# A change to a kernel

A Trainium2 kernel in raw Bass for eight cores. Each change is traced through the code before it is run; then its result is given, and at the end why.

## The inputs

From the reference program:

~~~python
kernel_name = 'mk_seq_preln_d1_jaxref_2048_43f538'
~~~

The reference program's inputs, by name, type and shape, before any split over the cores:

~~~text
L0_attn_x: float32 [4, 2048, 2048]
L0_attn_w_dq: float32 [2048, 768]
L0_attn_g_q: float32 [768]
L0_attn_w_uq: float32 [768, 3072]
L0_attn_w_dkv: float32 [2048, 512]
L0_attn_w_kr: float32 [2048, 64]
L0_attn_g_kv: float32 [512]
L0_attn_w_uk: float32 [512, 2048]
L0_attn_w_uv: float32 [512, 2048]
L0_attn_w_o: float32 [2048, 2048]
L0_ffn_wq_gate: int32 [5632, 2048]
L0_ffn_s_gate: float32 [5632]
L0_ffn_wq_up: int32 [5632, 2048]
L0_ffn_s_up: float32 [5632]
L0_ffn_wq_down: int32 [2048, 5632]
L0_ffn_s_down: float32 [2048]
~~~

## The kernel

This version passes the check below. Parts that the changes do not touch are left out, as marked.

~~~python
import math
import numpy as np
import ml_dtypes
import concourse.bass as bass
import concourse.mybir as mybir
from concourse.bass_utils import run_bass_kernel_spmd
F32 = mybir.dt.float32
BF16 = mybir.dt.bfloat16
I32 = mybir.dt.int32
AF = mybir.ActivationFunctionType
ALU = mybir.AluOpType
AX = mybir.AxisListType
S = 2048
DM = 2048
H = 16
NOPE = 128
RD = 64
VD = 128
QL = 768
KVL = 512
HID = 5632
NQ = 1024
# ... lines 23 to 35 left out
UNITS = 24
NU = H * UNITS
KRING = 3
LOOK = 2
LAG = 3
PRING = 6
ORDER = ((0, 0), (0, 1), (0, 2), (0, 3), (0, 4), (1, 0), (0, 5), (1, 1), (0, 6), (1, 2), (0, 7), (1, 3),
         (1, 8), (1, 9), (1, 10), (1, 11), (1, 4), (1, 12), (1, 5), (1, 13), (1, 6), (1, 14), (1, 7), (1, 15))
FIRST = (0, 5)
# ... lines 45 to 50 stand in the diff
C_MID = float(np.float32(2 * np.pi - C_HI))
C_LO = float(np.float64(2 * np.pi) - np.float64(C_HI) - np.float64(np.float32(C_MID)))
INV2PI = float(1.0 / (2 * np.pi))
LOG1E4_32 = float(np.log(10000.0) / 32.0)
class Count:
    def __init__(self, nc, name, table):
        self.guard = nc.semaphore(name)
        self.h = self.guard.__enter__()
        self.name, self.table, self.n = name, table, 0
    def up(self, *key, by=1):
        self.n += by
        self.table[(self.name,) + key] = self.n
        return self.h, by
    def dma(self, *key):
        return self.up(*key, by=16)
    def also(self, *key):
        self.table[(self.name,) + key] = self.n
    def at(self, *key):
        return self.h, self.table.get((self.name,) + key, 1)
    def now(self):
        return self.h, self.n
class Alloc:
# ... lines 73 to 83 left out
    def sb(self, name, shape, dt, side=None):
        return self.put(name, self.nc.sbuf_tensor("%s__%d" % (name, self.k), shape, dt, side=side))
    def ps(self, name, shape, dt=F32):
        return self.put(name, self.nc.psum_tensor("%s__%d" % (name, self.k), shape, dt))
    def free(self, *names):
        for name in sorted(names, key=lambda n: -self.order[n]):
            self.guards.pop(name).__exit__(None, None, None)
            self.order.pop(name)
class Mem:
    pass
def dram(nc):
# ... lines 95 to 97 left out
    d.x_own = inp("x_own", [NQ, DM])
    d.x_oth = inp("x_oth", [NQ, DM])
    d.pos = inp("pos", [128, NT])
    d.second = inp("second", [128, 1])
    d.w_kvr = inp("w_kvr", [128, 16, KVL + RD])
    d.w_cq = inp("w_cq", [128, 16, QL])
    d.g_q_b = inp("g_q_b", [128, QL])
    d.g_kv_b = inp("g_kv_b", [128, KVL])
# ... lines 106 to 108 left out
    d.w_uv = inp("w_uv", [128, 4, H * VD])
    d.w_o = inp("w_o", [H * VD, DM])
# ... lines 111 to 116 left out
    d.y_out = nc.dram_tensor("y", [NQ, DM], F32, kind="ExternalOutput").ap()
    d.x1_scr = nc.dram_tensor("x1_scr", [NQ, DM], F32, kind="Internal").ap()
    return d
def memory(nc):
    al, m = Alloc(nc), Mem()
    m.al = al
    sb, ps = al.sb, al.ps
    def at(name, shape, dt, kb):
        return nc.alloc_sbuf_tensor_at(name, shape, dt, offset=BASE + int(kb * 1024))
    m.iden = sb("iden", [128, 128], BF16)
    m.pick = sb("pick", [128, 255], BF16)
    m.mask = sb("mask", [128, 128], BF16)
    m.ones16 = sb("ones16", [64, 16], BF16)
    m.rec = [sb("rec%d" % i, [128, 2, 2], F32) for i in range(2)]
    m.epsln = sb("epsln", [128, 1], F32)
    m.epsrms = sb("epsrms", [128, 1], F32)
    m.sgate_c = sb("sgate_c", [128, NH], F32)
    m.sup_c = sb("sup_c", [128, NH], F32)
    m.pos = sb("pos", [128, NT], F32)
    m.second = sb("second", [128, 1], F32)
    m.invf = sb("invf", [128, 32], F32)
    m.invfr = sb("invfr", [128, 32], F32)
# ... lines 139 to 149 stand in the diff
    m.gq = at("gq", [128, QL], F32, 159)
    m.idif = at("idif", [128, 128], F32, 46)
    m.mdif = at("mdif", [128, 64], F32, 46.5)
    m.v = at("v", [128, H, 16, VD + 1], BF16, -0.5)
    m.wo_sb = at("wo_sb", [128, 16, DM], BF16, 0)
    m.kvT = at("kvT", [128, 4, S], BF16, 64)
    m.kpe = at("kpe", [65, S], BF16, 80)
    m.cqT = at("cqT", [128, 6, NQ], BF16, 84)
# ... lines 158 to 161 left out
    m.wuv = at("wuv", [128, 4, H * VD], BF16, 124)
    m.h = [at("h%d" % i, [128, DM], BF16, 164 + 4 * i) for i in range(2)]
    m.hT = [at("hT%d" % i, [128, 16, 128], BF16, 172 + 4 * i) for i in range(2)]
    m.gkv = at("gkv", [128, KVL], F32, 198)
    m.wkvr = at("wkvr", [128, 16, KVL + RD], BF16, 180)
    m.qa = at("qa", [128, 32, 32], F32, 152)
    m.qb = at("qb", [128, 32, 32], F32, 156)
    m.qr = [at("qr%d" % i, [128, H, 2, 32], BF16, 160 + 2 * i) for i in range(2)]
    m.qrs = [at("qrs%d" % i, [128, H, RD], BF16, 164 + 2 * i) for i in range(2)]
    m.qsq = [at("qsq%d" % i, [128, 512], BF16, 96 + 2 * i) for i in range(2)]
    m.q = at("q", [128, H, NQ], BF16, 136)
    m.qpe = at("qpe", [65, H, NQ], BF16, 168)
# ... lines 174 to 186 stand in the diff
    m.stg = [at("stg%d" % i, [128, 1024], I32, 168 + 4 * i) for i in range(STG)]
    m.b12 = at("b12", [128, 1024], BF16, 184)
    m.b21 = at("b21", [128, 1024], BF16, 186)
    m.wc = [at("wc%d" % i, [128, 1024], BF16, 188 + 2 * i if i < 2 else 156 + 2 * i if i < 6 else 180 + 2 * i if i < 10 else 64)
            for i in range(SLOTS)]
    m.c5 = [at("c5%d" % i, [128, 512], F32, 66 + 2 * i) for i in range(2)]
    m.c2 = at("c2", [128, 512], F32, 70)
    m.c1 = at("c1", [128, 512], F32, 72)
    m.c3 = at("c3", [128, 512], F32, 74)
    m.gate = at("gate", [128, 2, NQ], BF16, 76)
    m.act = [at("act%d" % i, [128, NQ], BF16, 2 * i if i < 32 else 136 + 2 * (i - 32)) for i in range(NH)]
# ... lines 198 to 201 left out
    m.ps_h = ps("ps_h", [128, 16, 128], BF16)
    m.ps_kv = ps("ps_kv", [128, 512])
    m.ps_v = [ps("ps_v%d" % i, [128, 512]) for i in range(2)]
    m.ps_cq = ps("ps_cq", [128, 1024])
    m.ps_t = ps("ps_t", [128, 8, 128], BF16)
    al.free("ps_t", "ps_cq", "ps_v1", "ps_v0", "ps_kv", "ps_h")
    m.ps_nq = ps("ps_nq", [128, 1024])
    m.ps_q = [ps("ps_q%d" % i, [128, 512]) for i in range(2)]
    m.ps_qp = ps("ps_qp", [128, 32, 32])
    m.ps_qt = ps("ps_qt", [64, 16, 128], BF16)
    al.free("ps_qt", "ps_qp")
    m.ps_q += [ps("ps_q%d" % i, [128, 512]) for i in (2, 3)]
    m.ps_k = [ps("ps_k%d" % i, [128, 512]) for i in range(2)]
    al.free("ps_k1", "ps_k0", "ps_q3", "ps_q2", "ps_q1", "ps_q0", "ps_nq")
    m.ps_s = [ps("ps_s%d" % i, [128, 512]) for i in range(3)]
    m.ps_f = ps("ps_f", [128, 512])
    m.ps_cx = [ps("ps_cx%d" % i, [128, 2, 512]) for i in range(2)]
    al.free("ps_cx1", "ps_cx0", "ps_f", "ps_s2", "ps_s1", "ps_s0")
    m.ps_o = [ps("ps_o%d" % i, [128, 512]) for i in range(6)]
    m.ps_t2 = ps("ps_t2", [128, 16, 128], BF16)
    al.free("ps_t2", *["ps_o%d" % i for i in range(6)])
    m.ps_m = [ps("ps_m%d" % i, [128, 512]) for i in range(8)]
    al.free(*["ps_m%d" % i for i in range(8)])
    m.ps_y = [ps("ps_y%d" % i, [128, 512]) for i in range(8)]
    return m
class Signals:
    def __init__(self, nc, table):
        self.every = []
        def c(name):
            self.every.append(Count(nc, name, table))
            return self.every[-1]
        self.pe, self.dve, self.act, self.pool = c("pe_done"), c("dve_done"), c("act_done"), c("pool_done")
        self.pos_in, self.gkv_in, self.small = c("pos_in"), c("gkv_in"), c("small_in")
        self.x_in = [c("x_in%d" % i) for i in range(6)]
# ... lines 236 to 257 left out
def head_of(u):
    return u // UNITS
def slot_of(u):
    return ORDER[u % UNITS][0]
def block_of(u):
    return ORDER[u % UNITS][1]
def first_of(u):
    return u % UNITS in FIRST
def last_of(u):
    return u % UNITS in LAST
def pass_of(u):
    return 2 * head_of(u) + slot_of(u)
def last_unit(p):
    return p // 2 * UNITS + LAST[p % 2]
# ... lines 272 to 277 left out
def key_step(i):
    return KEY_STEPS.index(i % UNITS) if head_of(i) < H - LOOK and i % UNITS in KEY_STEPS else None
def norm_step(i):
    return NORM_STEPS.index(i % UNITS) if head_of(i) < H - LOOK and i % UNITS in NORM_STEPS else None
def turn_step(i):
    if i % UNITS == TURN_STEPS[0]:
        return 2 * head_of(i)
    if i >= UNITS and i % UNITS == TURN_STEPS[1] - UNITS:
# ... lines 286 to 294 stand in the diff
    return {PEN: ("pe sums", n), KEYS: ("k", h, n), NORMS: ("k sums", h)}[kind]
def sync_program(e, d, m, s):
    def rows(n):
        src = d.x_oth if n < 8 else d.x_own
        e.dma_start(out=m.x[x_slot(n)][:, :], in_=src[(n % 8) * 128:(n % 8 + 1) * 128, :]).then_inc(*s.x_in[x_slot(n)].dma(n))
    rows(0)
    e.dma_start(out=m.pos[:, :], in_=d.pos).then_inc(*s.pos_in.dma("positions"))
    rows(1)
    e.dma_start(out=m.gkv[:, :], in_=d.g_kv_b).then_inc(*s.gkv_in.dma("g kv"))
    for n in range(2, NT):
        if 4 <= n < 8:
            e.wait_ge(*s.act.at("h", n - 4))
        elif n >= 10:
# ... lines 308 to 313 left out
    for h in range(H):
        e.wait_ge(*s.dve.at("bound", h))
        e.dma_start(out=m.qpe[64:65, h, :], in_=m.bnd[h:h + 1, :]).then_inc(*s.bound_in.dma(h))
    sync_second(e, d, m, s)
def gpsimd_program(e, d, m, s):
# ... lines 319 to 339 left out
    for t in range(8):
        b = t % 2
        e.wait_ge(*s.dve.at("q products", t))
        if t >= 2:
            e.wait_ge(*s.pe.at("q turned", t - 2))
            e.wait_ge(*s.act.at("q pe squares", t - 2))
        e.tensor_tensor(m.qr[b][:, :, 0, :], qa[:, :, 0, :], qb[:, :, 1, :], ALU.subtract).then_inc(*pool.up("q lower", t))
        e.tensor_tensor(m.qr[b][:, :, 1, :], qa[:, :, 1, :], qb[:, :, 0, :], ALU.add).then_inc(*pool.up("q rotated", t))
    def key_weights(g):
        e.dma_start(out=m.wuk[g % 2][:, :, :], in_=d.w_uk[g, :, :, :]).then_inc(*s.wuk_in[g % 2].dma(g))
    e.wait_ge(*s.pe.at("q pe", 7))
    key_weights(0)
    e.wait_ge(*s.act.at("h", 7))
# ... lines 353 to 362 stand in the diff
        h, a0 = head_of(i), start_of(i)
        if is_masked(i):
            z0 = a0 // 128 * 128
            e.wait_ge(*s.act.at("exp", i))
            e.tensor_tensor(m.p[:, i % PRING, z0:a0 + 64], m.p[:, i % PRING, z0:a0 + 64], m.mask[:, 64 + z0 - a0:128],
                            ALU.mult).then_inc(*pool.up("masked", i))
        if i % UNITS == 4:
# ... lines 370 to 377 left out
    out_rows(H - 2)
    out_rows(H - 1)
    gpsimd_second(e, d, m, s)
def tensor_program(t, d, m, s):
    pe = s.pe
    def turn(n):
# ... lines 384 to 389 left out
        for c in range(16):
            i = t.transpose(m.ps_h[:, c, :], m.h[n % 2][:, c * 128:(c + 1) * 128], m.iden[:, :])
            if c in (7, 15):
                i.then_inc(*pe.up("turned", n, c // 8))
    def project_kv(n):
# ... lines 395 to 398 left out
        for c in range(16):
            if n == 0 and c % 4 == 0:
                t.wait_ge(*s.wkvr_in[c // 4].at("kvr"))
            i = t.matmul(kv_bank(m, n)[:, :], m.hT[n % 2][:, c, :], m.wkvr[:, c, 0:KVL], start=(c == 0), stop=(c == 15))
        i.then_inc(*pe.up("kv", n))
    def project_rest(n):
# ... lines 405 to 415 left out
        for c in range(16):
            i = t.matmul(m.ps_cq[:, QL:QL + RD], hT[:, c, :], m.wkvr[:, c, KVL:KVL + RD], start=(c == 0), stop=(c == 15))
        i.then_inc(*pe.up("projected", n))
    def turn_kv(n):
# ... lines 420 to 423 left out
        elif n:
            t.wait_ge(*s.act.at("kvT", n - 1))
        for c in range(4):
            t.transpose(m.ps_t[:, c, :], m.kvn[n % 2][:, c * 128:(c + 1) * 128], m.iden[:, :])
        t.transpose(m.ps_t[0:64, 4, :], m.kvn[n % 2][:, KVL:KVL + RD], m.iden[:, :]).then_inc(*pe.up("kv turned", n))
    def turn_cq(n):
        t.wait_ge(*s.dve.at("cq", n))
        t.wait_ge(*s.dve.at("kvT", n))
        for c in range(6):
            i = t.transpose(m.ps_t[:, c, :], m.cqn[n % 2][:, c * 128:(c + 1) * 128], m.iden[:, :])
# ... lines 434 to 485 left out
    def turn_queries(n):
# ... lines 487 to 490 left out
        for h in range(H):
            i = t.transpose(m.ps_qt[:, h, :], rows[:, h, :], m.iden[:, :])
        i.then_inc(*pe.up("q turned", n))
    def query_half(h, n):
# ... lines 495 to 497 left out
            if h < 8:
                if h:
                    t.wait_ge(*(s.act if n else s.dve).at("q", j - 2))
                elif n:
                    t.wait_ge(*s.dve.at("v", 62))
            elif h < 10:
                if h == 8:
                    t.wait_ge(*(s.act if n else s.dve).at("q", j - 2))
                else:
                    t.wait_ge(*s.dve.at("q products", 7))
            else:
                t.wait_ge(*(s.act if n else s.dve).at("q", j - 4))
            for c in range(6):
                i = t.matmul(m.ps_q[n if h < 8 else j % 4][:, :], m.wq[1 + h // 8][:, c, (h % 8) * 128:(h % 8 + 1) * 128],
# ... lines 512 to 521 stand in the diff
            t.wait_ge(*s.wuk_in[g % 2].at(g))
        for c in range(4):
            i = t.matmul(out, m.wuk[g % 2][:, c, (h % 4) * 128:(h % 4 + 1) * 128], m.kvT[:, c, n * 512:(n + 1) * 512],
                         start=(c == 0), stop=(c == 3))
        i.then_inc(*pe.up("k", h, n))
    def key_norms(h, n, out, squares):
        t.wait_ge(*s.dve.at("k squares", h, n))
        r = 127 - 32 * n - h
        t.matmul(out, m.pick[:, r:r + 128], squares, start=(n == 0), stop=(n == 3)).then_inc(*pe.up("k norms", h, n))
    def first_task(j):
        kind, h, n = TASKS[j]
        out = m.ps_k[j % 2][:, :]
        if j >= 2:
            t.wait_ge(*s.dve.at(*task_event(j - 2)))
        else:
# ... lines 537 to 543 stand in the diff
            for k in range(4):
                key_norms(h, k, out, m.first_sq[k][:, :])
    for n in range(8):
        rotated_part(n)
        query_half(n, 0)
        query_half(n, 1)
        if n:
            query_norms(n - 1)
            turn_queries(n - 1)
    turn_queries(7)
    for h in range(8, H):
        j = 2 * (h - TASK_HEAD)
        query_half(h, 0)
# ... lines 557 to 568 stand in the diff
            h, sl, kc, a0 = head_of(i), slot_of(i), block_of(i), start_of(i)
            if i % UNITS == 0:
                t.wait_ge(*s.bound_in.at(h))
            if i >= 3:
                t.wait_ge(*s.act.at("exp", i - 3))
            t.matmul(m.ps_s[i % 3][:, a0:512], m.kno[h % KRING][:, kc * 128:(kc + 1) * 128],
                     m.q[:, h, sl * 512 + a0:(sl + 1) * 512], start=True, stop=False)
            t.matmul(m.ps_s[i % 3][:, a0:512], m.kpe[:, kc * 128:(kc + 1) * 128],
# ... lines 577 to 580 left out
        hk = head_of(i) + LOOK
        n = key_step(i)
        if n is not None:
            if n or hk > LOOK:
                t.wait_ge(*(s.dve.at("k", hk, n - 1) if n else s.dve.at("k sums", hk - 1)))
            project_keys(hk, n, m.ps_f[:, :])
        n = norm_step(i)
        if n is not None:
            if n == 0:
                t.wait_ge(*s.dve.at("k", hk, 3))
            key_norms(hk, n, m.ps_f[:, :], m.ksq[n][:, :])
        if i < LAG:
            continue
        u = i - LAG
        h, kc, a0, b = head_of(u), block_of(u), start_of(u), slot_of(u)
        t.wait_ge(*ready(s, u))
        if u == 0:
            t.wait_ge(*s.pool.at("column of ones"))
        if first_of(u):
            if pass_of(u) >= 2:
                t.wait_ge(*s.dve.at("ctx", pass_of(u) - 2))
            elif b:
                t.wait_ge(*s.dve.at("k sums", LOOK - 1))
        for j in range(a0 // 128, 4):
            i_mm = t.matmul(m.ps_cx[b][:, j // 2, j % 2 * (VD + 1):(j % 2 + 1) * (VD + 1)], m.p[:, u % PRING, j * 128:(j + 1) * 128],
                            m.v[:, h, kc, :], start=first_of(u) and j % 2 == 0, stop=last_of(u) and j == 3,
                            skip_group_check=True)
        i_mm.then_inc(*pe.up("values", u))
    tensor_second(t, d, m, s)
def turn_context(t, m, s, p):
    t.wait_ge(*s.dve.at("ctx rows", p))
    for j in range(4):
        c = 256 * (j // 2 * 4 + 3) + j % 2 * 128
        i = t.transpose(m.ps_cx[p % 2][:, :, :].rearrange("p b c -> p (b c)").bitcast(BF16)[:, c:c + 128],
                        m.cxn[p % 2][:, j * 128:(j + 1) * 128], m.iden[:, :])
    i.then_inc(*s.pe.up("ctx turned", p))
def vector_program(v, d, m, s):
# ... lines 618 to 620 left out
    v.memset(m.ones16[:, :], 1.0).then_inc(*dve.up("ones"))
    v.memset(m.mask[:, 0:64], 0.0).then_inc(*dve.up("mask zeros"))
    v.memset(m.pick[:, :], 0.0).then_inc(*dve.up("zeros"))
    v.memset(m.epsln[:, :], LN_EPS).then_inc(*dve.up("eps"))
    v.memset(m.epsrms[:, :], RMS_EPS).then_inc(*dve.up("eps"))
    v.memset(m.kpe[64:65, :], 1.0).then_inc(*dve.up("ones row"))
# ... lines 627 to 629 left out
    v.tensor_scalar(m.iden[:, :], m.idif[:, :], 0.0, None, ALU.is_equal).then_inc(*dve.up("identity"))
    v.wait_ge(*s.act.at("freq"))
    v.wait_ge(*s.pos_in.at("positions"))
    for n in range(NT):
        v.tensor_scalar(m.ta[:, n, :], m.invf[:, :], m.pos[:, n:n + 1], None, ALU.mult).then_inc(*dve.up("angle"))
    after()
    v.tensor_scalar(m.tk[:, :, :], m.ta[:, :, :], INV2PI, None, ALU.mult).then_inc(*dve.up("turns"))
# ... lines 637 to 640 left out
    for part in (C_HI, C_MID, C_LO):
        after()
        v.tensor_scalar(m.t1[:, :, :], m.tk[:, :, :], part, None, ALU.mult).then_inc(*dve.up("part"))
# ... lines 644 to 647 left out
    def stats(n):
        st = m.st[n % 3]
# ... lines 650 to 652 left out
        for j in range(4):
            v.bn_stats(st[:, 6 * j:6 * j + 6], m.x[x_slot(n)][:, j * 512:(j + 1) * 512]).then_inc(*dve.up("stats", n, j))
        after()
        v.bn_aggr(st[:, 24:26], st[:, 0:24]).then_inc(*dve.up("var", n))
        v.wait_ge(*s.act.at("dev", n))
        v.reciprocal(st[:, 27:28], st[:, 26:27]).then_inc(*dve.up("rdev", n))
        after()
        v.tensor_scalar(st[:, 28:29], st[:, 24:25], st[:, 27:28], -1.0, ALU.mult, ALU.mult).then_inc(*dve.up("shift", n))
# ... lines 661 to 665 left out
    def kv_rows(n):
# ... lines 667 to 672 left out
        v.scalar_tensor_tensor(m.kvn[n % 2][:, 0:KVL], kv_bank(m, n)[:, :], rs[:, 4:5], m.gkv[:, :],
                               ALU.mult, ALU.mult).then_inc(*dve.up("kv", n))
    def rotate_key(n):
        v.wait_ge(*(s.act.at("cq dev", n) if n >= 8 else s.pe.at("projected", n)))
        kr = m.ps_cq[:, QL:QL + RD].rearrange("p (two f) -> p two f", two=2)
        v.tensor_tensor(m.ra[:, 0:2, :], kr, m.cos[:, n, :].unsqueeze(1).to_broadcast([128, 2, 32]), ALU.mult).then_inc(*dve.up("k cos", n))
        v.tensor_tensor(m.ra[:, 2:4, :], kr, m.sin[:, n, :].unsqueeze(1).to_broadcast([128, 2, 32]), ALU.mult).then_inc(*dve.up("k sin", n))
        after()
        v.tensor_sub(m.kvn[n % 2][:, KVL:KVL + 32], m.ra[:, 0, :], m.ra[:, 3, :]).then_inc(*dve.up("k lower", n))
        v.tensor_add(m.kvn[n % 2][:, KVL + 32:KVL + 64], m.ra[:, 1, :], m.ra[:, 2, :]).then_inc(*dve.up("k rotated", n))
    def cq_rows(n):
# ... lines 684 to 688 left out
        v.scalar_tensor_tensor(m.cqn[n % 2][:, :], m.ps_cq[:, 0:QL], rs[:, 5:6], m.gq[:, :],
                               ALU.mult, ALU.mult).then_inc(*dve.up("cq", n))
# ... lines 691 to 704 left out
    v.tensor_scalar(m.tk[:, :, :], m.tk[:, :, :], 2.0, None, ALU.mult).then_inc(*dve.up("sine 2"))
    v.tensor_scalar(m.t2[:, :, :], m.t1[:, :, :], -2.0, 1.0, ALU.mult, ALU.add).then_inc(*dve.up("cosine 2"))
# ... lines 707 to 711 left out
    v.tensor_scalar(m.sin[:, :, :], m.t1[:, :, :], 2.0, None, ALU.mult).then_inc(*dve.up("sin"))
    v.tensor_scalar(m.cos[:, :, :], m.t2[:, :, :], -2.0, 1.0, ALU.mult, ALU.add).then_inc(*dve.up("cos"))
    for n in range(8):
# ... lines 715 to 720 left out
        if n == 7:
            v.wait_ge(*s.small.at("constants"))
            v.tensor_scalar(m.mask[64:128, 64:128], m.mdif[64:128, :], 0.0, m.second[64:128, 0:1], ALU.mult, ALU.add).then_inc(*dve.up("mask"))
# ... lines 724 to 750 left out
    def query_sums(n):
        v.wait_ge(*s.act.at("q pe squares", n))
        v.reduce_sum(m.qsf[:, n % 2, :], m.qrs[n % 2][:, :, :], AX.X).then_inc(*dve.up("q pe sums of", n))
        after()
        v.tensor_copy(m.qs[:, n, :], m.qsf[:, n % 2, :]).then_inc(*dve.up("q pe sums", n))
# ... lines 756 to 758 left out
    for n in range(8):
# ... lines 760 to 762 left out
        v.tensor_tensor(m.qa[:, :, :], m.ps_qp[:, :, :], m.cos[:, 8 + n, :].unsqueeze(1).to_broadcast([128, 32, 32]),
                        ALU.mult).then_inc(*dve.up("q cos", n))
        v.tensor_tensor(m.qb[:, :, :], m.ps_qp[:, :, :], m.sin[:, 8 + n, :].unsqueeze(1).to_broadcast([128, 32, 32]),
                        ALU.mult).then_inc(*dve.up("q products", n))
# ... lines 767 to 769 left out
    query_sums(7)
    def key_rows(h, n, ps):
        v.wait_ge(*s.pe.at("k", h, n))
        v.tensor_copy(m.kno[h % KRING][:, n * 512:(n + 1) * 512], ps).then_inc(*dve.up("k", h, n))
    def key_squares(h, n, out):
        after()
        v.tensor_tensor(out, m.kno[h % KRING][:, n * 512:(n + 1) * 512], m.kno[h % KRING][:, n * 512:(n + 1) * 512],
# ... lines 777 to 783 stand in the diff
        for n in range(1, 4):
            v.tensor_copy(m.kmx[0:16, n:n + 1], m.kmx[32 * n:32 * n + 16, 0:1]).then_inc(*dve.up("k max", h, n))
    def bound(h):
        k2, z, r, w = [m.kmx[0:16, 16 + i:17 + i] for i in range(4)]
        after()
        v.reduce_max(k2, m.kmx[0:16, 0:4], AX.X).then_inc(*dve.up("k max of", h))
        after()
        v.tensor_scalar(z.bitcast(I32), k2.bitcast(I32), 0.5, ROOT_BITS, ALU.mult, ALU.add).then_inc(*dve.up("root guess", h))
        after()
        v.reciprocal(r, z).then_inc(*dve.up("over guess", h))
        after()
        v.scalar_tensor_tensor(w, k2, r, z, ALU.mult, ALU.add).then_inc(*dve.up("root", h))
# ... lines 796 to 804 stand in the diff
        if kind == PEN:
            v.wait_ge(*s.pe.at("pe sums", n))
            v.tensor_copy(m.pen[32 * n:32 * n + 16, :], ps[0:16, :]).then_inc(*dve.up("pe sums", n))
        elif kind == KEYS:
            key_rows(h, n, ps[:, :])
# ... lines 810 to 815 stand in the diff
        if h == 8:
            v.wait_ge(*s.pe.at("q", 15))
            v.memset(m.pen[:, :], 0.0).then_inc(*dve.up("pe zeros"))
            after()
# ... lines 820 to 827 stand in the diff
        v.reciprocal(m.rec[p % 2][:, :, :], cx[:, :, :, VD]).then_inc(*dve.up("one over sum", p))
        after()
        if p >= 2:
            v.wait_ge(*s.pe.at("ctx turned", p - 2))
        v.tensor_tensor(m.cxn[p % 2][:, :].rearrange("p (b t c) -> p b t c", b=2, t=2), cx[:, :, :, 0:VD],
                        m.rec[p % 2][:, :, :].unsqueeze(3).to_broadcast([128, 2, 2, VD]), ALU.mult).then_inc(*dve.up("ctx rows", p))
    def context_columns(p):
        h, sl = p // 2, p % 2
        v.wait_ge(*s.pe.at("ctx turned", p))
        v.tensor_copy(m.q[:, h, sl * 512:(sl + 1) * 512].rearrange("p (b c) -> p b c", b=2),
                      m.ps_cx[sl][:, :, :].rearrange("p b c -> p (b c)").bitcast(BF16).rearrange("p (b c) -> p b c", b=2)[:, :, 768:1024]
                      ).then_inc(*dve.up("ctx", p))
    for i in range(NU + LAG):
        hk = head_of(i) + LOOK
# ... lines 842 to 844 left out
        n = key_step(i)
        if n is not None:
            key_rows(hk, n, m.ps_f[:, :])
        if i >= LAG and last_of(i - LAG):
            normalise(pass_of(i - LAG))
        if n is not None:
            key_squares(hk, n, m.ksq[n][:, :])
# ... lines 852 to 858 stand in the diff
    off, c0 = (64, n * 256) if n < 8 else (0, (n - 8) * 256)
    e.wait_ge(*s.pe.at("kv turned", n))
    copy(m.kvT[:, :, c0:c0 + 256].rearrange("p c (b k) -> p c b k", b=2)[:, :, :, off:off + 64],
         m.ps_t[:, 0:4, :].rearrange("p c (b k) -> p c b k", b=2)).then_inc(*count.up("kvT rows", n))
    copy(m.kpe[0:64, c0:c0 + 256].rearrange("p (b k) -> p b k", b=2)[:, :, off:off + 64],
         m.ps_t[0:64, 4, :].rearrange("p (b k) -> p b k", b=2)).then_inc(*count.up("kvT", n))
def scalar_program(a, d, m, s):
# ... lines 866 to 869 left out
    a.activation(m.invf[:, :], m.invfr[:, :], AF.Exp, scale=-LOG1E4_32).then_inc(*act.up("freq"))
    a.wait_ge(*s.dve.at("reduced"))
    a.activation(m.tk[:, :, :], m.ta[:, :, :], AF.Sin, scale=0.25).then_inc(*act.up("sine"))
    def deviation(n):
        st = m.st[n % 3]
        a.wait_ge(*s.dve.at("var", n))
        a.activation(st[:, 26:27], st[:, 25:26], AF.Sqrt, bias=m.epsln[:, 0:1]).then_inc(*act.up("dev", n))
    def normalise(n):
        st = m.st[n % 3]
# ... lines 879 to 881 left out
        a.activation(m.h[n % 2][:, :], m.x[x_slot(n)][:, :], AF.Identity, bias=st[:, 28:29], scale=st[:, 27:28]).then_inc(*act.up("h", n))
# ... lines 883 to 889 left out
    def kv_root(n):
# ... lines 891 to 894 left out
        a.activation(m.kvn[n % 2][:, 0:KVL], kv_bank(m, n)[:, :], AF.Square, accum_out=rs[:, 0:1]).then_inc(*act.up("kv squares", n))
        after()
        a.activation(rs[:, 2:3], rs[:, 0:1], AF.Sqrt, scale=1.0 / KVL, bias=m.epsrms[:, 0:1]).then_inc(*act.up("kv dev", n))
    def cq_root(n):
# ... lines 899 to 902 left out
        a.activation(m.cqn[n % 2][:, :], m.ps_cq[:, 0:QL], AF.Square, accum_out=rs[:, 1:2]).then_inc(*act.up("cq squares", n))
        after()
        a.activation(rs[:, 3:4], rs[:, 1:2], AF.Sqrt, scale=1.0 / QL, bias=m.epsrms[:, 0:1]).then_inc(*act.up("cq dev", n))
# ... lines 906 to 915 left out
    a.activation(m.t2[:, :, :], m.t1[:, :, :], AF.Sqrt, bias=1.0, scale=-1.0).then_inc(*act.up("trig"))
# ... lines 917 to 943 left out
    def rotated_squares(n):
        a.wait_ge(*s.pool.at("q rotated", n))
        if n >= 2:
            a.wait_ge(*s.dve.at("q pe sums", n - 2))
        a.activation(m.qrs[n % 2][:, :, :], m.qr[n % 2][:, :, :, :].rearrange("p h two f -> p h (two f)"),
                     AF.Square).then_inc(*act.up("q pe squares", n))
# ... lines 950 to 952 left out
    def query_rows(h):
        a.wait_ge(*s.pe.at("q", 2 * h + 1))
        a.activation(m.q[:, h, 512:1024], m.ps_q[1 if h < 8 else (2 * h + 1) % 4][:, :], AF.Copy).then_inc(*act.up("q", 2 * h + 1))
        for n in (1, 0):
# ... lines 957 to 960 left out
            if h:
                a.wait_ge(*s.pe.at("q norms", h - 1, n))
            a.activation(m.qsq[n][:, :], m.q[:, h, n * 512:(n + 1) * 512], AF.Square).then_inc(*act.up("q squares", h, n))
    for n in range(8):
        if n:
            rotated_squares(n - 1)
        query_rows(n)
        if n:
            rotated_columns(n - 1)
    rotated_squares(7)
# ... lines 971 to 990 stand in the diff
B22, B12, B11, B21 = range(4)
M5, M3, M1, M2, M4, M6, M7 = range(7)
NM = NH
OUT = {"c12": (0, 1), "c21": (1, 0), "c22": (1, 1), "c11": (0, 0)}
BANKS_Y = (4, 5, 6, 7, 2, 3, 0, 1)
def piece_cast(s, n):
# ... lines 997 to 999 left out
def product_bank(m, i, r):
    return m.ps_m[(5 * i + {M6: M3, M7: M1}.get(r, r)) % 8]
def sync_second(e, d, m, s):
# ... lines 1003 to 1014 left out
    for tt in range(8):
        b = tt % 2
        if tt >= 2:
            e.wait_ge(*s.act.at("ln2 h", tt - 2))
            e.wait_ge(*s.x1_out[b].at(tt - 2))
        else:
            e.wait_ge(*s.pe.at("k", H - 1, 3))
        e.dma_start(out=m.x1t[b][:, :], in_=d.x_own[tt * 128:(tt + 1) * 128, :]).then_inc(*s.xr_in[b].dma("ln2", tt))
# ... lines 1023 to 1026 left out
def gpsimd_second(e, d, m, s):
    for tt in range(8):
        e.wait_ge(*s.dve.at("x1", tt, 3))
        e.dma_start(out=d.x1_scr[tt * 128:(tt + 1) * 128, :], in_=m.x1t[tt % 2][:, :]).then_inc(*s.x1_out[tt % 2].dma(tt))
# ... lines 1031 to 1034 left out
    for ds in range(4):
        for tt in range(8):
            i = ds * 8 + tt
# ... lines 1038 to 1042 left out
            e.dma_start(out=m.x1r[b][:, :],
                        in_=d.x1_scr[tt * 128:(tt + 1) * 128, ds * 512:(ds + 1) * 512]).then_inc(*s.x1_in[b].dma(i))
    for i in range(28, 32):
        b = i % 4
        e.wait_ge(*s.dve.at("y", i))
        e.dma_start(out=d.y_out[(i % 8) * 128:(i % 8 + 1) * 128, 1536:2048], in_=m.y1[b][:, :]).then_inc(*s.y_out[b].dma(i))
    for i in range(28, 32):
        e.wait_ge(*s.y_out[i % 4].at(i))
def o_bank(tt, ds):
    return (tt * 4 + ds) % 6
# ... lines 1053 to 1063 stand in the diff
    def out_part(n, c):
        tt, ds = n // 4, n % 4
        return t.matmul(m.ps_o[n % 6][:, :], m.q[:, c, tt * 128:(tt + 1) * 128],
                        m.wo_sb[:, c, ds * 512:(ds + 1) * 512], start=(c == 0), stop=(c == 15))
    for n in range(6):
        if n == 4:
            t.wait_ge(*s.dve.at("ctx", 2 * H - 2))
# ... lines 1071 to 1076 left out
    turn_context(t, m, s, 2 * H - 1)
# ... lines 1078 to 1080 left out
                t.wait_ge(*s.dve.at("ctx", 2 * c))
                t.wait_ge(*s.wo_in[c].at("o"))
            i = out_part(n, c)
        i.then_inc(*pe.up("o", n // 4, n % 4))
    t.wait_ge(*s.dve.at("ctx", 2 * H - 1))
    for n in range(6, 32):
        t.wait_ge(*s.dve.at("x1", (n - 6) // 4, (n - 6) % 4))
# ... lines 1088 to 1094 stand in the diff
            t.wait_ge(*s.act.at("cast", 4 * i + (B22 if r == M5 else B11)))
        else:
            t.wait_ge(*s.dve.at("mix", i, r))
        n = 5 * i + r - 8
        if r == M6:
            t.wait_ge(*s.dve.at("c12", i))
        elif r == M7:
            t.wait_ge(*s.dve.at("c22 part", i))
        elif n >= 0:
            if n % 5 == M5:
                t.wait_ge(*s.act.at("c5", n // 5))
            elif n % 5 == M3:
                t.wait_ge(*s.dve.at("c22", n // 5))
            elif n % 5 == M1:
                t.wait_ge(*s.dve.at("c11", n // 5))
            elif n % 5 == M2:
# ... lines 1111 to 1125 left out
    t.wait_ge(*s.dve.at("left read", 7))
    product(0, M2)
    t.wait_ge(*s.act.at("right", 7))
# ... lines 1129 to 1140 left out
    for ds in range(4):
        g0 = PIECES + ds * 22
        def part(s0, s1, tt):
            for sec in range(s0, s1):
                for j in range(2):
                    hc = sec * 2 + j
                    i = t.matmul(m.ps_y[BANKS_Y[tt]][:, :], m.act[hc][:, tt * 128:(tt + 1) * 128],
# ... lines 1148 to 1151 left out
        for tt in range(8):
            if ds:
                t.wait_ge(*s.dve.at("y", (ds - 1) * 8 + tt))
            elif tt == 0:
                t.wait_ge(*s.dve.at("c11", NM - 2))
            elif tt == 3:
                t.wait_ge(*s.act.at("c5", NM - 1))
            elif tt == 4:
                t.wait_ge(*s.act.at("c2", NM - 1))
            elif tt == 5:
                t.wait_ge(*s.dve.at("c21", NM - 1))
            elif tt == 6:
                t.wait_ge(*s.dve.at("c22", NM - 1))
            elif tt == 7:
# ... lines 1166 to 1170 left out
        for sec in range(4, 18):
            t.wait_ge(*s.dve.at("cast", g0 + sec))
            for j in range(2):
                hc = sec * 2 + j
                for tt in range(8):
                    i = t.matmul(m.ps_y[BANKS_Y[tt]][:, :], m.act[hc][:, tt * 128:(tt + 1) * 128],
# ... lines 1177 to 1180 left out
        if ds == 0:
            t.wait_ge(*s.dve.at("act", NM - 1, "c11"))
        for tt in range(8):
            part(18, 22, tt).then_inc(*pe.up("y", ds * 8 + tt))
        for sec in range(18, 22):
            pe.also("used", g0 + sec)
def vector_second(v, d, m, s):
# ... lines 1188 to 1198 left out
    def left_first(tt):
        half, cols = tt // 4, slice(tt % 4 * 128, (tt % 4 + 1) * 128)
        turned, x11 = m.ps_t2[:, 0:8, :], m.xc[M3][:, :, cols]
        v.wait_ge(*s.pe.at("h2 turned", tt, 0))
        if half == 0:
            v.tensor_copy(x11, turned).then_inc(*dve.up("left read", tt))
        else:
            v.tensor_sub(m.xc[M6][:, :, cols], turned, x11).then_inc(*dve.up("left less", tt))
    def left_rest(tt):
        half, cols = tt // 4, slice(tt % 4 * 128, (tt % 4 + 1) * 128)
        turned = m.ps_t2[:, 0:8, :]
        x11, x22, less = m.xc[M3][:, :, cols], m.xc[M4][:, :, cols], m.xc[M7][:, :, cols]
        v.wait_ge(*s.act.at("right", tt))
        if half == 0:
            v.wait_ge(*dve.at("left read", tt))
            v.tensor_add(m.xc[M5][:, :, cols], x11, less).then_inc(*dve.up("tok sum", tt))
            return
        v.tensor_add(m.xc[M1][:, :, cols], x11, x22).then_inc(*dve.up("cross sum", tt))
        v.tensor_add(m.xc[M2][:, :, cols], turned, x22).then_inc(*dve.up("left read", tt))
        v.tensor_sub(less, less, x22).then_inc(*dve.up("cross less", tt))
    def blend(i, r):
# ... lines 1220 to 1229 left out
        elif r >= 2:
            v.wait_ge(*s.pe.at("o", 7, 3))
            if r >= 6 or i:
                v.wait_ge(*s.pe.at("h2 turned", 7, 1))
        v.tensor_tensor(slot(m, i, r)[:, :], x[:, :], y[:, :], op).then_inc(*dve.up("mix", i, r))
    def gated(i, which, c):
# ... lines 1236 to 1241 left out
        v.scalar_tensor_tensor(m.act[hc][:, a * 512:(a + 1) * 512], c[:, :], m.sup_c[:, hc:hc + 1],
                               m.gate[:, b, a * 512:(a + 1) * 512], ALU.mult, ALU.mult).then_inc(*dve.up("act", i, which))
    for tt in range(8):
        b = tt % 2
        st = m.st2[b]
        for ds in range(4):
            v.wait_ge(*s.pe.at("o", tt, ds))
            if ds == 0:
                v.wait_ge(*s.xr_in[b].at("ln2", tt))
            xp = m.x1t[b][:, ds * 512:(ds + 1) * 512]
# ... lines 1252 to 1267 stand in the diff
    blend(0, M1)
    left_rest(7)
    blend(0, M4)
    blend(0, M6)
    blend(0, M7)
    for i in range(NM):
        c5 = m.c5[i % 2]
# ... lines 1275 to 1313 left out
    for ds in range(4):
        for sec in range(22):
            n = PIECES + ds * 22 + sec + AHEAD
            if n < PIECES + 88:
                cast(n)
        for tt in range(8):
            i = ds * 8 + tt
# ... lines 1321 to 1324 left out
            v.tensor_mul(m.y1[b][:, :], m.ps_y[BANKS_Y[tt]][:, :], m.sdbc[:, ds * 512:(ds + 1) * 512]).then_inc(*dve.up("scaled", i))
# ... lines 1326 to 1328 left out
def scalar_second(a, d, m, s):
    act = s.act
    def right(tt):
        a.wait_ge(*s.pe.at("h2 turned", tt, 1))
        out = m.xc[M7] if tt < 4 else m.xc[M4]
        a.activation(out[:, :, tt % 4 * 128:(tt % 4 + 1) * 128], m.ps_t2[:, 8:16, :], AF.Copy).then_inc(*act.up("right", tt))
    def cast(i, j):
# ... lines 1336 to 1343 left out
        elif j == B21:
# ... lines 1345 to 1347 left out
        else:
# ... lines 1349 to 1355 left out
            elif i:
                a.wait_ge(*s.pe.at("h2 turned", 7, 1))
            elif r == M2:
                a.wait_ge(*s.pe.at("o", 7, 3))
        a.activation(out[:, :], m.stg[n % STG][:, :], AF.Copy, bias=-128.0).then_inc(*act.up("cast", n))
    def silu(i, which, c):
        if i % 2:
            return
        ta, b = OUT[which]
        a.wait_ge(*s.dve.at(which, i))
        if i:
            a.wait_ge(*s.dve.at("act", i - 1, which))
        a.activation(m.gate[:, b, ta * 512:(ta + 1) * 512], c[:, :], AF.Silu,
                     scale=m.sgate_c[:, i + b:i + b + 1]).then_inc(*act.up("silu", i, which))
# ... lines 1370 to 1384 stand in the diff
    right(7)
    cast(0, B21)
    for i in range(NM):
        c5 = m.c5[i % 2]
        a.wait_ge(*s.pe.at("m", i, M5))
        if i >= 2 and i % 2:
            a.wait_ge(*s.dve.at("act", i - 2, "c11"))
        elif i >= 2:
# ... lines 1393 to 1405 left out
        elif i:
# ... lines 1407 to 1411 left out
def lay_out(table):
    nc = bass.Bass("TRN2", target_bir_lowering=False)
    d, m, s = dram(nc), memory(nc), Signals(nc, table)
# ... lines 1415 to 1422 left out
def build_nc():
    table = {}
    lay_out(table)
    return lay_out(table)
# ... lines 1427 to 1433 left out
def kernel(**inputs):
# ... lines 1435 to 1438 left out
    w_uq = f("L0_attn_w_uq").reshape(QL, H, NOPE + RD)
    w_kr = f("L0_attn_w_kr")
    w = {
        "w_kvr": rows_of(np.concatenate([f("L0_attn_w_dkv"), w_kr], axis=1), 16),
        "w_cq": rows_of(f("L0_attn_w_dq"), 16),
        "w_uq_pe": rows_of(np.ascontiguousarray(w_uq[:, :, NOPE:]).reshape(QL, H * RD), 6),
# ... lines 1445 to 1462 left out
    strips = np.arange(S).reshape(16, 2, 64)
# ... lines 1464 to 1474 left out
    y = np.empty((4, S, DM), dtype=np.float32)
# ... lines 1476 to 1479 left out
~~~

## The check

Each version is built for the chip and then run in the instruction-level simulator with its race detector on. The run must end, and the outputs must be finite and agree with the reference within bounds. A version can fail by a data race, a semaphore race, a deadlock, NaN or inf, wrong values, a read of memory that it has not written, or a refusal by the build. The simulator fills memory that was never written with NaN and refuses most reads of bytes that still belong to an earlier tile. The race detector takes semaphore waits and drains, with what follows from them, as order. Queue order serves between TensorE's matmuls and transposes, except in the row-tile case below; on another engine it does not order a compute instruction's write after an earlier compute instruction's read, whatever the distance. It also counts as data races, when nothing orders them, two engines on one PSUM bank and 32-partition quadrant, reads included; two matmuls from different row tiles of one tiling mode into one bank and quadrant; and two Pool instructions in which different Q7 cores both read or both write the same 16 partitions, the cores being counted from each operand's start partition. A wait on an engine's compute instruction covers its earlier compute instructions. Most reads of SBUF or PSUM bytes last written under another tensor's name are refused, padding included.

## Change 1, to the kernel above

~~~diff
--- before.py
+++ after.py
@@ -45,6 +45,7 @@
 LAST = (10, 23)
 KEY_STEPS = (2, 7, 12, 17)
 NORM_STEPS = (20, 21, 22, 23)
+BOUND_STEP = 8
 TURN_STEPS = (16, 30)
 ROOT_BITS = float(0x1FBD1DF5)
 C_HI = 6.28125
@@ -139,11 +140,12 @@
     m.st = [sb("st%d" % i, [128, 32], F32) for i in range(3)]
     m.st2 = [sb("st2%d" % i, [128, 32], F32) for i in range(2)]
     m.rs = [sb("rs%d" % i, [128, 8], F32) for i in range(2)]
+    m.warm = sb("warm", [128, 1], F32)
     m.qs = sb("qs", [128, 8, 16], BF16)
     m.qsf = sb("qsf", [128, 2, 16], F32)
     m.kmx = sb("kmx", [128, 32], F32)
     m.ra = sb("ra", [128, 4, 32], F32)
-    m.kvn = [sb("kvn%d" % i, [128, KVL + RD], BF16) for i in range(2)]
+    m.kvn = [at("kvn%d" % i, [128, KVL + RD], BF16, -2.75 + 1.125 * i) for i in range(2)]
     m.x = [at("x%d" % i, [128, DM], F32, 8 * i if i < 4 else 140 + 8 * (i - 4)) for i in range(6)]
     m.ta, m.tk, m.t1, m.t2 = [at("trig%d" % i, [128, NT, 32], F32, 32 + 2 * i) for i in range(4)]
     m.cqn = [at("cqn%d" % i, [128, QL], BF16, 156 + 1.5 * i) for i in range(2)]
@@ -174,13 +176,14 @@
     m.kno = [at("kno%d" % i, [128, S], BF16, 108 + 4 * i if i < 2 else 88) for i in range(KRING)]
     m.pen = at("pen", [128, 512], F32, 116)
     m.sums = at("sums", [128, 512], F32, 118)
-    m.bnd = at("bnd", [16, NQ], BF16, 120)
+    m.bnd = at("bnd", [16, NQ], BF16, -2.5)
+    m.kpe_sq = at("kpe_sq", [64, S], BF16, 164)
     m.first_sq = [at("first_sq%d" % i, [128, 512], BF16, 104 + i) for i in range(4)]
     m.wuk = [at("wuk%d" % i, [128, 4, 512], BF16, 100 + 4 * i) for i in range(2)]
     m.ksq = [at("ksq%d" % i, [128, 512], BF16, 84 + i) for i in range(4)]
     m.p = at("p", [128, PRING, 512], BF16, 92)
-    m.cxn = [at("cxn%d" % i, [128, 512], BF16, 98 + i) for i in range(2)]
-    m.qn = at("qn", [16, NQ], F32, 132)
+    m.cxn = [at("cxn%d" % i, [128, 512], BF16, 124 + i) for i in range(2)]
+    m.qn = [at("qn%d" % i, [16, NQ], F32, 120 + 12 * i) for i in range(2)]
     m.x1t = [at("x1t%d" % i, [128, DM], F32, 64 + 8 * i) for i in range(2)]
     m.h2 = [at("h2%d" % i, [128, DM], BF16, 192 + 4 * i) for i in range(2)]
     m.xc = [at("xc%d" % i, [128, 8, 512], BF16, 80 + 8 * i) for i in range(7)]
@@ -286,9 +289,12 @@
         return 2 * head_of(i) - 1
     return None
 PEN, KEYS, NORMS = range(3)
-TASKS = [(PEN, 0, n) for n in range(4)]
+TASKS = []
 for _h in range(LOOK):
-    TASKS += [(KEYS, _h, _n) for _n in range(4)] + [(NORMS, _h, 3)]
+    TASKS += [(KEYS, _h, _n) for _n in range(4)]
+    if _h == 0:
+        TASKS += [(PEN, _h, _n) for _n in range(4)]
+    TASKS += [(NORMS, _h, 3)]
 TASK_HEAD = H - len(TASKS) // 2
 def task_event(j):
     kind, h, n = TASKS[j]
@@ -353,10 +359,11 @@
     e.wait_ge(*s.dve.at("mask"))
     e.memset(m.v[:, :, :, VD:VD + 1], 1.0).then_inc(*pool.up("column of ones"))
     e.wait_ge(*s.pe.at("q", 2 * H - 1))
-    e.wait_ge(*s.pe.at("q norms", H - 1, 1))
-    e.memset(m.p[:, :, :], 0.0).then_inc(*pool.up("p zeros"))
+    e.memset(m.p[:, 1, 0:64], 0.0).then_inc(*pool.up("p zeros", 1))
+    e.memset(m.p[:, 3, 128:192], 0.0).then_inc(*pool.up("p zeros", 3))
     e.wait_ge(*s.pe.at("k norms", LOOK - 1, 3))
     key_weights(1)
+    e.wait_ge(*pool.at("p zeros", 3))
     def out_rows(c):
         e.dma_start(out=m.wo_sb[:, c, :], in_=d.w_o[c * 128:(c + 1) * 128, :]).then_inc(*s.wo_in[c].dma("o"))
     for i in range(NU):
@@ -512,10 +519,16 @@
                              m.cqT[:, c, n * 512:(n + 1) * 512], start=(c == 0), stop=(c == 5))
             i.then_inc(*pe.up("q", j))
     def query_norms(h):
+        if h == 8:
+            t.wait_ge(*s.act.at("q length", 0))
         for n in range(2):
             t.wait_ge(*s.act.at("q squares", h, n))
             t.matmul(m.ps_nq[:, n * 512:(n + 1) * 512], m.pick[:, 127 - h:255 - h], m.qsq[n][:, :],
-                     start=(h == 0), stop=(h == H - 1)).then_inc(*pe.up("q norms", h, n))
+                     start=(h % 8 == 0), stop=(h % 8 == 7)).then_inc(*pe.up("q norms", h, n))
+    def rotated_norms(g):
+        t.wait_ge(*s.dve.at("q pe sums", 7))
+        for n in range(8):
+            t.matmul(m.ps_nq[0:16, n * 128:(n + 1) * 128], m.qs[:, n, :], m.iden[:, :], start=False, stop=False)
     def project_keys(h, n, out):
         g = h // 4
         if h % 4 == 0 and n == 0:
@@ -537,7 +550,7 @@
             t.wait_ge(*s.act.at("q pe", 7))
         if kind == PEN:
             t.wait_ge(*s.act.at("k pe squares", n))
-            t.matmul(out[0:16, :], m.ones16[:, :], m.first_sq[n][0:64, :], start=True, stop=True).then_inc(*pe.up("pe sums", n))
+            t.matmul(out[0:16, :], m.ones16[:, :], m.kpe_sq[:, n * 512:(n + 1) * 512], start=True, stop=True).then_inc(*pe.up("pe sums", n))
         elif kind == KEYS:
             project_keys(h, n, out)
         else:
@@ -557,12 +570,11 @@
         if h >= TASK_HEAD:
             first_task(j)
         query_half(h, 1)
+        if h in (8, 10):
+            rotated_norms(h // 10)
         query_norms(h - 1)
         if h >= TASK_HEAD:
             first_task(j + 1)
-    t.wait_ge(*s.dve.at("q pe sums", 7))
-    for n in range(8):
-        t.matmul(m.ps_nq[0:16, n * 128:(n + 1) * 128], m.qs[:, n, :], m.iden[:, :], start=False, stop=False)
     query_norms(H - 1)
     for i in range(NU + LAG):
         if i < NU:
@@ -777,7 +789,9 @@
                         ALU.mult).then_inc(*dve.up("k squares", h, n))
     def key_sums(h, ps):
         v.wait_ge(*s.pe.at("k norms", h, 3))
+        v.wait_ge(*dve.at("pe sums", 3))
         v.tensor_tensor(m.sums[:, :], ps, m.pen[:, :], ALU.add).then_inc(*dve.up("k sums", h))
+    def key_max(h):
         after()
         v.reduce_max(m.kmx[:, 0:1], m.sums[:, :], AX.X).then_inc(*dve.up("k max", h, 0))
         after()
@@ -796,9 +810,9 @@
         after()
         if h:
             v.wait_ge(*s.bound_in.at(h - 1))
-        else:
-            v.wait_ge(*s.act.at("q length"))
-        v.tensor_scalar(m.bnd[:, :], m.qn[:, :], w, -0.51, ALU.mult, ALU.mult).then_inc(*dve.up("bound", h))
+        if h % 8 == 0:
+            v.wait_ge(*s.act.at("q length", h // 8))
+        v.tensor_scalar(m.bnd[:, :], m.qn[h // 8][:, :], w, -0.51, ALU.mult, ALU.mult).then_inc(*dve.up("bound", h))
     def first_task(j):
         kind, h, n = TASKS[j]
         ps = m.ps_k[j % 2]
@@ -810,6 +824,8 @@
             key_squares(h, n, m.first_sq[n][:, :])
         else:
             key_sums(h, ps[:, :])
+            key_max(h)
+            bound(h)
     for h in range(8, H):
         j = 2 * (h - TASK_HEAD)
         query_rows(h)
@@ -820,8 +836,6 @@
         if h >= TASK_HEAD:
             first_task(j)
             first_task(j + 1)
-    bound(0)
-    bound(1)
     def normalise(p):
         v.wait_ge(*s.pe.at("values", last_unit(p)))
         cx = m.ps_cx[p % 2][:, :, 0:2 * (VD + 1)].rearrange("p b (t c) -> p b t c", c=VD + 1)
@@ -852,7 +866,9 @@
         n = norm_step(i)
         if n == 3:
             key_sums(hk, m.ps_f[:, :])
-            bound(hk)
+        if i % UNITS == BOUND_STEP and LOOK < hk <= H:
+            key_max(hk - 1)
+            bound(hk - 1)
     context_columns(2 * H - 1)
     vector_second(v, d, m, s)
 def kv_columns(copy, e, m, s, count, n):
@@ -971,20 +987,24 @@
     rotated_columns(7)
     a.wait_ge(*s.dve.at("q pe sums", 7))
     def rotated_key_squares(n):
-        a.activation(m.first_sq[n][0:64, :], m.kpe[0:64, n * 512:(n + 1) * 512], AF.Square).then_inc(*act.up("k pe squares", n))
+        a.activation(m.kpe_sq[:, n * 512:(n + 1) * 512], m.kpe[0:64, n * 512:(n + 1) * 512], AF.Square).then_inc(*act.up("k pe squares", n))
     for h in range(8, H):
         if h < 12:
             rotated_key_squares(h - 8)
         query_rows(h)
+        if h == 8:
+            a.wait_ge(*s.pe.at("q norms", 7, 1))
+            a.activation(m.qn[0][:, :], m.ps_nq[0:16, :], AF.Sqrt).then_inc(*act.up("q length", 0))
     a.wait_ge(*s.pe.at("q norms", H - 1, 1))
-    a.activation(m.qn[:, :], m.ps_nq[0:16, :], AF.Sqrt).then_inc(*act.up("q length"))
+    a.activation(m.qn[1][:, :], m.ps_nq[0:16, :], AF.Sqrt).then_inc(*act.up("q length", 1))
+    a.activation(m.warm[:, :], m.epsln[:, :], AF.Exp).then_inc(*act.up("exponential table"))
     for i in range(NU):
         a0 = start_of(i)
         a.wait_ge(*s.pe.at("scores", i))
         if i >= PRING:
             a.wait_ge(*s.pe.at("values", i - PRING))
-        elif i == 0:
-            a.wait_ge(*s.pool.at("p zeros"))
+        elif i in (1, 3):
+            a.wait_ge(*s.pool.at("p zeros", i))
         a.activation(m.p[:, i % PRING, a0:512], m.ps_s[i % 3][:, a0:512], AF.Exp, scale=SCALE).then_inc(*act.up("exp", i))
     scalar_second(a, d, m, s)
 BLOCKS = ((1, 1), (0, 1), (0, 0), (1, 0))
@@ -1053,11 +1073,13 @@
 def tensor_second(t, d, m, s):
     pe = s.pe
     def turn(tt):
-        t.wait_ge(*s.act.at("ln2 h", tt))
+        t.wait_ge(*s.act.at("ln2 h left", tt))
         if tt:
             t.wait_ge(*s.dve.at("left read", tt - 1))
             t.wait_ge(*s.act.at("right", tt - 1))
         for c in range(16):
+            if c == 8:
+                t.wait_ge(*s.act.at("ln2 h", tt))
             i = t.transpose(m.ps_t2[:, c, :], m.h2[tt % 2][:, c * 128:(c + 1) * 128], m.iden[:, :])
             if c in (7, 15):
                 i.then_inc(*pe.up("h2 turned", tt, c // 8))
@@ -1088,7 +1110,7 @@
         for c in range(16):
             i = out_part(n, c)
         i.then_inc(*pe.up("o", n // 4, n % 4))
-        if n % 4 == 3 and n >= 7:
+        if n == 7 or n > 7 and n % 4 == 1:
             turn(n // 4 - 1)
     def product(i, r):
         if r in (M5, M2):
@@ -1252,16 +1274,19 @@
             v.tensor_add(xp, m.ps_o[o_bank(tt, ds)][:, :], xp).then_inc(*dve.up("x1", tt, ds))
             v.wait_ge(*dve.now())
             v.bn_stats(st[:, ds * 6:(ds + 1) * 6], xp).then_inc(*dve.up("x1 stats", tt, ds))
+            if tt >= 2 and ds == 2:
+                left_first(tt - 1)
+                left_rest(tt - 1)
         v.wait_ge(*dve.now())
         v.bn_aggr(st[:, 24:26], st[:, 0:24]).then_inc(*dve.up("ln2 var", tt))
-        if tt:
-            left_first(tt - 1)
+        if tt == 1:
+            left_first(0)
         v.wait_ge(*s.act.at("ln2 dev", tt))
         v.reciprocal(st[:, 27:28], st[:, 26:27]).then_inc(*dve.up("ln2 rdev", tt))
         v.wait_ge(*dve.now())
         v.tensor_scalar(st[:, 28:29], st[:, 24:25], st[:, 27:28], -1.0, ALU.mult, ALU.mult).then_inc(*dve.up("ln2 shift", tt))
-        if tt:
-            left_rest(tt - 1)
+        if tt == 1:
+            left_rest(0)
         if tt == 4:
             blend(0, M3)
     left_first(7)
@@ -1370,15 +1395,19 @@
     for tt in range(8):
         b = tt % 2
         st = m.st2[b]
+        if tt >= 2:
+            right(tt - 1)
         a.wait_ge(*s.dve.at("ln2 var", tt))
         a.activation(st[:, 26:27], st[:, 25:26], AF.Sqrt, bias=m.epsln[:, 0:1]).then_inc(*act.up("ln2 dev", tt))
         a.wait_ge(*s.dve.at("ln2 shift", tt))
         if tt >= 2:
             a.wait_ge(*s.pe.at("h2 turned", tt - 2, 1))
-        a.activation(m.h2[b][:, :], m.x1t[b][:, :], AF.Identity, bias=st[:, 28:29],
+        a.activation(m.h2[b][:, 0:1024], m.x1t[b][:, 0:1024], AF.Identity, bias=st[:, 28:29],
+                     scale=st[:, 27:28]).then_inc(*act.up("ln2 h left", tt))
+        a.activation(m.h2[b][:, 1024:2048], m.x1t[b][:, 1024:2048], AF.Identity, bias=st[:, 28:29],
                      scale=st[:, 27:28]).then_inc(*act.up("ln2 h", tt))
-        if tt:
-            right(tt - 1)
+        if tt == 1:
+            right(0)
         if tt in (2, 3):
             cast(0, tt - 2)
     cast(0, B11)
~~~

### Trace

1. Hunks in order.
 - New BOUND_STEP = 8.
 - New `m.warm`; `m.kvn` leaves the stack for offsets -2.75 and -1.625 KiB.
 - `m.bnd` to -2.5; new `m.kpe_sq` at 164; `m.cxn` to 124/125; `m.qn` becomes two buffers, at 120 and 132.
 - TASKS puts head 0's KEYS before PEN.
 - Pool zeros only p slot 1 columns 0:64 and slot 3 columns 128:192.
 - `ps_nq` is used as two groups of eight heads, with `rotated_norms` in each.
 - `key_max` and `bound` are split from `key_sums` and moved.
 - ACT: `kpe_sq`, two "q length" events, an Exp into `warm`, and waits for p zeros at i = 1 and 3.
 - Second phase: "ln2 h left", turn points, and the places of `left_first`, `left_rest` and `right`.

2. `kvn` and `bnd`. Each kvn is 576·2 = 1152 B, so the pair fills -2816 to -512, exactly up to `m.v` at -0.5 KiB. The stack loses 2304 B and gains the 4 B of `warm` with any padding. BASE is left out, so the total cannot be formed; nothing printed shows an overlap. `bnd` takes 2048 B, -2560 to -512, on 16 partitions over kvn. Its first write follows DVE's wait for the k norms, long after PE's last `turn_kv`, and its reader is sync's DMA after "bound". The bytes are written under the new name first.

3. `kpe_sq` spans 164..168, which is also both qrs buffers and q heads 14 and 15 (q starts at 136, 2 KiB a head). Is qrs still being read? ACT passes `a.wait_ge(*s.dve.at("q pe sums", 7))` before the squares, which covers all those reads. Is q head 14 written before PEN reads? There are 14 tasks, so TASK_HEAD = 9: h=9 tasks 0,1; h=11 tasks 4,5 (PEN 0,1); h=12 tasks 6,7 (PEN 2,3); h=13 NORMS 0 and KEYS 1,0; h=15 KEYS 1,3 and NORMS 1. Head 14's copies wait for "q" 28 or 29, later on PE than task 7, and such a wait covers earlier PE work. ACT writes the squares at h=8..11, and PEN waits for each n. Closed.

4. Task order. Tasks 0 and 1 wait for "q pe" 7, whatever their kind; later ones wait for `task_event(j - 2)`. `first_sq` is now written first by head 0's squares, after the PE event "k". Head 1's rewrite comes after a "k" wait that lies behind NORMS 0 on PE. `key_sums` needs `pen` complete: PEN 3 is task 7 and NORMS 0 task 8, with an added wait on "pe sums" 3. `pen` is memset at h=8, before any PEN.

5. `ps_nq`. At h=8 PE runs rotated_norms(8 // 10 = 0), then query_norms(7), whose `stop` ends group 0. At h=9 query_norms(8) waits for "q length" 0 and starts the bank again; at h=10 rotated_norms(1) precedes query_norms(9). Does the second `start` destroy a sum still needed? ACT copies the root to qn[0] first, and PE waits for that. Each rotated part falls inside its own group, after `start`. By the Trainium skill's PSUM page, a matmul without `first_mm` adds where the bit is set, and the pick matmul writes all 128 rows of every column. ACT's wait for q norms 7,1 comes after query_rows(8), whose "q" 17 precedes query_norms(7) on PE, so no cycle forms.

6. qn placement. qn[0] is 120..124. The wq lines are left out; the pen wait on "q" 15 and the wuk wait on "q pe" 7 are consistent with the first two 12 KiB blocks being 100..112 and 112..124. qn[0] is written after "q norms" 7, after all "q" up to 15. Third weights at 124..136 would fit the old qn at 132, and qn[1] and the new cxn are written after all queries. bound(h) takes row h of qn[h // 8]; heads 0 and 8 wait for their own length event. Values are preserved.

7. `bound` timing. bound(0) runs at task 8 and bound(1) at task 13, which waits for bound_in(0) from sync, itself free to proceed. In the loop, head 1 step 8 gives hk=3, so key_max(2), using sums from head 0 step 23; head 14 gives key_max(15). PE needs bound_in(2) at unit 48, and DVE issues bound(2) in iteration 32. Does key_sums overwrite `sums` during the old reduce? `bound` has `after()` waits after that read. Closed.

8. p zeros. `start_of` is left out; 64-query strips suggest a0 = 64·kc in slot 0. Unit 1: a0=64, z0=0, so 0:64 must exist; unit 3: a0=192, z0=128, so 128:192. Unit 6 (block 5, a0=320, z0=256) reuses slot 0, filled whole by unit 0. Unit 10 (a0=448, z0=384) reuses slot 4, where unit 4 wrote 256:512. Unit 13 uses slot 1 after unit 7's full row. So only the two zeroed strips are unwritten. Pool waits on its own event before masking, and ACT waits at 1 and 3. Slots 1 and 3 lie at 93 and 95, over cqT, free after "q" 31. Slots 4 and 5 over qsq are written after scores 4 and 5, behind the norms on PE.

9. `warm` reads the initialised `epsln` and has no reader. cxn at 124 meets xc index 5 only after turn_context has been read.

10. Second phase on PE: turn(0) at n=7, turn(1) at 9, turn(2) at 13, turn(6) at 29. turn(1) needs tile 1's rows (o 4..7), left read 0 and right 0. DVE at tt=1 does left_first(0), shift, left_rest(0); ACT issues right(0) after h of tile 1. Both precede. At tt=2, DVE's ds 2 waits for o number 10, behind turn(1); left_rest(1) waits for right(1), which ACT runs first at tt=2, before needing var 2. At tt=5, left_rest(4) follows o 22, ahead of turn(5) at 25. At tt=7, left_rest(6) follows o 30, behind turn(6). No circle appears.

11. Split h2. Transposes 0..7 read columns 0:1024 after "ln2 h left"; c=8 waits for "ln2 h". The x1t reload waits for the second half, so covers both. `ps_t2` is two 2 KiB banks, and each turn waits for both readers of the previous one. blend(0, M3) at tt=4 follows left_first(3) at ds 2.

12. Ranking: no certain fault was found. Remaining exposure lies in the stack top against -2.75 KiB and the hidden weight offsets. The riskiest new access is `kpe_sq` over q heads 14 and 15, closed by the query copies' waits on `pe.at("q", 2 * h)` and `pe.at("q", 2 * h + 1)` behind PEN 3. A pass is the forecast.

Verdict before the run: it passes the check (chance of passing: 83 in 100).

### Result

The version read memory that it had not written, or went out of bounds.

~~~text
RuntimeError: Attempt to read data for psum tensor ps_nq__32 (id: 7) accessed memory that's potentially conflicting with
  - ps_s0__41 (line 80, 
~~~

## Trying a fix

The message, cut after `ps_s0`, says that a read of `ps_nq` met bytes already taken by `ps_s0`. `ps_nq` holds 1024 fp32 columns, two banks; after `al.free`, `ps_s0` and `ps_s1` reuse both. The last reader is ACT's square root into `qn[1]`, "q length" 1. The first score matmul waits for `s.bound_in.at(h)` with h = 0. Before the change, `bound(0)` waited for the only "q length", so scores came after that read. Now `bound(0)` waits for "q length" 0 alone, and PE runs from `query_norms(H - 1)` into scores 0 while ACT has yet to read. Trace step 5 guards only the second `start`. PE must wait for "q length" 1 before the loop; a wait in `bound(0)` would undo the early bound. This one covers both banks.

~~~diff
--- before.py
+++ after.py
@@ -577,4 +577,5 @@
             first_task(j + 1)
     query_norms(H - 1)
+    t.wait_ge(*s.act.at("q length", 1))
     for i in range(NU + LAG):
         if i < NU:
~~~

Scores 0 and 1 now follow ACT's last read of `ps_nq`. No circle forms: that read needs only "q norms" 15,1, issued before the new wait. The banks of `ps_q0` to `ps_q3` are covered by "q squares" of head 15, and `ps_k` by the wait on "k sums" 1. No count or space changes. The risk left is a later fault in the masked strips, the hidden stack or the second phase, none of which showed up in the recount. Chance of passing: 85 in 100.

The patched version passed the check.

The run confirms that the wait before the loop closes the read of `ps_nq`; the patched version was not run on a chip. It cures the fault by ordering and holds back nothing that could safely go first: scores 0 writes the first bank of `ps_nq`, so it must follow that read in any case, and the later scores and the first key step stand behind it in PE's queue. The same wait at unit 0 inside the loop would serve. In `bound(0)` it would not merely "undo the early bound": PE's norms of head 15 need DVE's later copies, so it would deadlock.

## Why change 1 failed

PSUM is handed out as a stack in `memory`, so a tensor placed after an `al.free` takes the freed banks, and its first writer needs an order after the last reader of the old tensor. Before the change that order was indirect: ACT's single "q length" went through `bound(0)` on DVE and sync's DMA to PE's wait on `bound_in`. Splitting the event left only the first half on that path.

A chip would be exposed too (not run): by the Trainium skill's PSUM page a TensorE write and a ScalarE read of one bank and quadrant at once raise `PSUM_COLLISION` and spoil the read; a later read would take scores for the lengths of heads 8 to 15.

The trace in hindsight. Step 6 went wrong with "Values are preserved." That heads 0 and 8 wait for their own length event is true. The step checked which row each bound uses, but not what else the removed `else: v.wait_ge(*s.act.at("q length"))` had ordered. Step 5 treated `ps_nq` only as two accumulation groups and stopped at the restart; it never asked who takes its banks after group 1. The patched version adds that order on PE.

A smaller slip in step 6: `bound(h)` computes all 16 rows, and sync picks `m.bnd[h:h + 1, :]`. Another slip, harmless here, is in step 8: the `qsq` buffers are 1 KiB each at 96 and 98, so of the p slots only slot 4 lies over one, and slot 5 at 97 lies between them. Step 12, having missed the second read of `ps_nq`, ranked the wrong access as riskiest. The task numbers of step 3 and the byte counts of step 2 recount correctly.

To carry over. When one event is split in two and a wait moves to the earlier half, trace every consumer downstream of that wait for the later half's read, including the tensor that next takes the same PSUM banks.
